# A change to a kernel

A Trainium2 kernel in raw Bass. Each change is traced through the code before it is run; then its result is given, and at the end why.

## The inputs

The reference program's inputs, by name, type and shape:

~~~text
L0_attn_x: float32 [16, 512, 128]
L0_attn_W_kv: float32 [128, 32]
L0_attn_g_kv: float32 [32]
L0_attn_W_kdec: float32 [32, 128]
L0_attn_W_vdec: float32 [32, 128]
L0_attn_W_q: float32 [128, 64]
L0_attn_W_qdec: float32 [64, 128]
L0_attn_W_krope: float32 [128, 512]
L0_attn_W_qrope: float32 [64, 512]
L0_attn_W_o: float32 [128, 128]
L0_ffn_router_w: float32 [16, 128]
L0_ffn_correction_bias: float32 [16]
L0_ffn_gate_w: float32 [16, 128, 32]
L0_ffn_up_w: float32 [16, 128, 32]
L0_ffn_down_w: float32 [16, 32, 128]
L0_ffn_shared_gate_w: float32 [256, 128]
L0_ffn_shared_up_w: float32 [256, 128]
L0_ffn_shared_down_w: float32 [128, 256]
~~~

## The kernel

This version passes the check below. Parts that the changes do not touch are left out, as marked.

~~~python
import concourse.bass as bass
from concourse import mybir
from contextlib import ExitStack
B, T, C = 16, 512, 128
NH, HD, RD = 16, 8, 32
FD = HD + RD
QR, KR = 64, 32
E, NG, HE = 16, 4, 32
EG = E // NG
TOPG, TOPK = 2, 4
HS = 256
P = 128
NT = T // P
RMS_EPS, LN_EPS = 1e-6, 1e-5
BH = P // FD
FR = BH * FD
SLOTS = (2 * NH + BH - 1) // BH * BH
FB = SLOTS // BH
HG = 4
GROUPS = NH // HG
PAIRS = NH // 2
SCALE = 1.0 / float(FD) ** 0.5
HIDDEN = -1e30
SLOT = 32
VW = HD + 1
PS = 5
MAX_STEPS = (((0, 3, 0),), ((0, 2, 0), (0, 0, 384)), ((1, 3, 0),), ((1, 2, 0), (1, 0, 384)),
             ((0, 1, 0), (1, 1, 256)))
EXP_STEPS = (((0, 0, 0),), ((0, 1, 0), (0, 3, 384)), ((1, 0, 0),), ((1, 1, 0), (1, 3, 384)),
             ((0, 2, 0), (1, 2, 256)))
SB = PS * PAIRS
HALVES = 2
CHUNKS = 6
AHEAD = 13
def steady_steps():
    at = [[] for _ in range(SB)]
    def put(step, *item):
        at[step].append(item)
# ... lines 39 to 71 left out
STEADY = steady_steps()
ITEMS = {phase: [item for item in STEADY if item[1] in batches] for phase, batches in
         (("before", (1,)), ("first", (0, 1)), ("steady", (-1, 0, 1)), ("last", (-1, 0)), ("after", (-1,)))}
SCRATCH = ("turn_x", "latents", "k_rope", "q_rope", "contents", "features", "turn_heads",
           "project_out", "turn_x1", "logits")
SCRATCH_BANKS = (2, 3)
def scratch_uses(b, phase):
    def uses(p):
        return [item for item in ITEMS[p] if item[0] in SCRATCH]
    n0, n1, n2, n3 = (len(uses(p)) // 2 for p in ("before", "first", "steady", "last"))
    start = {"before": 0, "first": n0, "steady": n2 * (b - 1) + (n0 + n1), "last": n0 + n1 + n2 * (B - 2),
             "after": n0 + n1 + n2 * (B - 2) + n3}[phase]
    return {item: (n % 2, start + (n // 2 + 1)) for n, item in enumerate(uses(phase))}
def slots_of(n, i, half):
    heads = [h for h in range(NH * half // HALVES, NH * (half + 1) // HALVES) if (n * NH + h) % BH == i]
    return heads[0], heads[-1] + 1, (n * NH + heads[0]) // BH, (n * NH + heads[-1]) // BH + 1
STACKED = 16 * CHUNKS * BH
def after(engine, semaphore, value):
    if not isinstance(value, int) or value > 0:
        engine.wait_ge(semaphore, value)
def mla_moe_kernel(nc, x, w_qkv, w_kvdec, g_kv, w_qdec, w_krope, w_qrope, w_o, router, bias,
                   gate, up, down, sgate, sup, sdown, cos, sin, out, x1_dram, x1t_dram, cw_dram):
    f32, f32r, bf16 = mybir.dt.float32, mybir.dt.float32r, mybir.dt.bfloat16
    ALU, ACT, AX = mybir.AluOpType, mybir.ActivationFunctionType, mybir.AxisListType
    ctx = ExitStack()
    def sb(name, shape, dt=f32):
        return ctx.enter_context(nc.sbuf_tensor(name, shape, dt))
    def sem(name):
        return ctx.enter_context(nc.semaphore(name))
    with ctx:
# ... lines 102 to 113 left out
        ident = sb("ident", [P, P])
# ... lines 115 to 117 left out
        mhalf = sb("mhalf", [P, NT])
        tick = sb("tick", [P, 2])
# ... lines 120 to 126 left out
        feat = sb("feat", [P, 2, SLOTS, FD])
        turned = [sb("tk", [P, NH, RD]), sb("tq", [P, NH, RD])]
        hi = sb("hi", [P, FB, T], f32r)
        lo = sb("lo", [P, FB, T], f32r)
# ... lines 131 to 140 left out
        st6 = sb("st6", [P, NT, 6])
        mv = sb("mv", [P, NT, 2])
        ve = sb("ve", [P, NT])
        rstd = sb("rstd", [P, NT])
# ... lines 145 to 159 left out
        psum = ctx.enter_context(nc.psum_tensor("psum", [P, 8, T], f32))
# ... lines 161 to 163 left out
        CONSTS = 9
# ... lines 165 to 193 left out
        s_cw = sem("expert_weights_ready")
# ... lines 195 to 198 left out
        FE = E * HE
        FH = FE + HS
        HB = FH // P
        arena = probs[:, :, :, :].rearrange("p a s t -> p (a s t)")
        taken = [0]
        def view(size):
            taken[0] += size
            return arena[:, taken[0] - size:taken[0]]
        wge, wue, wsh, wdn = view(FE), view(FE), view(2 * HS), view(FH)
        xd = [view(NT * C).rearrange("p (n d) -> p n d", n=NT) for _ in range(2)]
        xdt = [view(T) for _ in range(2)]
        cwd = [view(NT * E).rearrange("p (n e) -> p n e", n=NT) for _ in range(2)]
        act_out = [view(FH) for _ in range(2)]
        hid = [view(FH) for _ in range(2)]
        hidt = [view(FH).rearrange("p (k t) -> p k t", k=HB) for _ in range(2)]
        zd = [view(NT * C).rearrange("p (n d) -> p n d", n=NT) for _ in range(2)]
        yd = [v[:, :, :] for v in (xn, x1)]
        s_we = sem("expert_matrices_loaded")
        s_dx = [sem(f"chunk_loaded{q}") for q in range(2)]
        s_g = sem("gates_made")
        s_u = sem("hidden_made")
        s_act = sem("gates_activated")
        s_hid = sem("hidden_multiplied")
        s_hw = sem("hidden_weighted")
        s_ht = sem("hidden_transposed")
        s_hta = sem("hidden_copied_by_scalar")
        s_htv = sem("hidden_copied_by_vector")
        s_yd = sem("down_projected")
        s_zd = sem("residual_added")
        s_vd = sem("chunk_variance_ready")
        s_rd = sem("chunk_rstd_ready")
        s_od = sem("chunk_normalised")
        s_out = [sem(f"chunk_stored{q}") for q in range(2)]
        s_dvd = sem("dve_chain_of_experts")
        block = ctx.enter_context(nc.Block())
        @block.sync
        def _(sp):
            for dst, src in ((wqkv[:, :], w_qkv), (wkvd[QR:QR + KR, 0:2 * P], w_kvdec), (gkv[QR:QR + KR, :], g_kv),
# ... lines 237 to 240 left out
                             (sin_sb[:, :, :], sin.rearrange("(n p) d -> p n d", p=P))):
                sp.dma_start(dst, src).then_inc(s_w, 16)
            def attend(b, phase):
                use = scratch_uses(b, phase)
                for item in ITEMS[phase]:
                    kind, d, u, k = item
                    c = b + d
                    if kind == "load_x":
                        after(sp, s_qct, c)
                        sp.dma_start(xn[:, :, :], x[c].rearrange("(n p) d -> p n d", p=P)).then_inc(s_x, 16)
                    elif kind == "load_residual":
                        after(sp, s_x1, NT * c)
                        sp.dma_start(xr[:, :, :], x[c].rearrange("(n p) d -> p n d", p=P)).then_inc(s_xr, 16)
                    elif kind == "stack":
                        if k == 0:
                            if u == 0:
                                n, made = use[("features", 1, NT - 1, 2)]
                                after(sp, s_read[n], made)
                            after(sp, s_exp, SB * c - (SB // 2 if u == 0 else 0))
                        n, part = k // 3, k % 3
                        stack, source = ((ks, (hi, lo, hi)), (qs, (hi, hi, lo)))[n]
                        for i in range(BH):
                            h0, h1, f0, f1 = slots_of(n, i, u)
                            sp.dma_start(stack[part * FD:part * FD + FD, h0:h1:BH, :].bitcast(f32),
                                         source[part][i * FD:i * FD + FD, f0:f1, :].bitcast(f32)).then_inc(s_stk[u], 16)
                    elif kind == "rows":
                        after(sp, s_mh, GROUPS * c + u + 1)
                        after(sp, s_ml, GROUPS * c + u + 1)
                        for n in range(2):
                            sp.dma_start(qs[3 * FD + n:3 * FD + n + 1, HG * u:HG * u + HG, :].bitcast(f32),
                                         rows[:, 0, n, :].bitcast(f32)).then_inc(s_row[u], 16)
                    elif kind == "turn_x1":
                        after(sp, s_x1, NT * c + NT)
                        sp.dma_start(x1_dram[c].rearrange("(n p) d -> p n d", p=P), x1[:, :, :]).then_inc(s_kept, 16)
                    elif kind == "logits":
                        n, made = use[("turn_x1", -1, 0, 0)]
                        after(sp, s_read[n], made)
                        sp.dma_start(x1t_dram[c], x1t[:, :]).then_inc(s_keptt, 16)
                    elif kind == "route" and u == 6:
                        after(sp, s_cw, c + 1)
                        sp.dma_start(cw_dram[c], cw[:, :, :].rearrange("p n e -> p (n e)")).then_inc(s_keptw, 16)
            attend(-1, "before")
            attend(0, "first")
# ... lines 284 to 291 left out
            for dst, src in ((wge, gate), (wue, up), (wsh[:, 0:HS], sgate), (wsh[:, HS:], sup),
                             (wdn[:, 0:FE].rearrange("p (k c) -> p k c", c=C), down.rearrange("(k p) c -> p k c", p=P)),
                             (wdn[:, FE:].rearrange("p (k c) -> p k c", c=C), sdown.rearrange("(k p) c -> p k c", p=P))):
                sp.dma_start(dst, src).then_inc(s_we, 16)
            with sp.Fori(0, B // 2) as i:
                for q in range(2):
                    b = 2 * i + q
                    sp.wait_ge(s_u, NT * 2 * i)
                    sp.wait_ge(s_zd, NT * 2 * i)
                    sp.dma_start(xd[q], x1_dram[b].rearrange("(n p) d -> p n d", p=P)).then_inc(s_dx[q], 16)
                    sp.dma_start(xdt[q], x1t_dram[b]).then_inc(s_dx[q], 16)
                    sp.dma_start(cwd[q].rearrange("p n e -> p (n e)"), cw_dram[b]).then_inc(s_dx[q], 16)
                for q in range(2):
                    b = 2 * i + q
                    sp.wait_ge(s_od, NT * b + NT)
                    sp.dma_start(out[b].rearrange("(n p) d -> p n d", p=P), yd[q]).then_inc(s_out[q], 16)
            for q in range(2):
                sp.wait_ge(s_out[q], 16 * (B // 2))
        @block.gpsimd
        def _(pool):
            pool.memset(ident[:, :], 0.0).then_inc(s_zero, 1)
            pool.memset(identb[:, :], 0.0).then_inc(s_zero, 1)
            pool.memset(maskb[:, :], 0.0).then_inc(s_zero, 1)
            pool.memset(lower[:, :, :], 0.0).then_inc(s_zero, 1)
            pool.memset(feat[:, :, 2 * NH:, :], 0.0).then_inc(s_zero, 1)
            pool.memset(ones[:, :], 1.0).then_inc(s_const, 1)
            pool.memset(mhalf[:, :], -0.5).then_inc(s_const, 1)
            pool.wait_ge(s_zero, 5)
            for m in (ident, identb):
                pool.affine_select(out=m[:, :], in_=m[:, :], compare_op=ALU.not_equal, fill=1.0, base=0,
                                   pattern=[[-1, P]], channel_multiplier=1).then_inc(s_const, 1)
            pool.affine_select(out=maskb[:, :], in_=maskb[:, :], compare_op=ALU.is_ge, fill=HIDDEN, base=0,
                               pattern=[[-1, P]], channel_multiplier=1).then_inc(s_const, 1)
            pool.affine_select(out=lower[:, :, :], in_=lower[:, :, :], compare_op=ALU.is_ge, fill=1.0, base=0,
                               pattern=[[-1, E], [1, E]], channel_multiplier=0).then_inc(s_const, 1)
            def attend(b, phase):
                use = scratch_uses(b, phase)
                for item in ITEMS[phase]:
                    kind, d, u, k = item
                    c = b + d
                    if kind == "contents":
                        if u == 0:
                            after(pool, s_va, c)
                        after(pool, s_ms, NT * c + u + 1)
                        pool.tensor_tensor(out=rr[:, u:u + 1], in0=ms[:, u:u + 1], in1=mhalf[:, 0:1],
                                           op=ALU.pow).then_inc(s_rr, 1)
                    elif kind in ("k_rope", "q_rope"):
                        n = kind == "q_rope"
                        bank, made = use[item]
                        after(pool, s_read[bank], made)
                        rope = feat[:, u % 2, NH * n:NH * n + NH, HD:]
                        pool.tensor_tensor(out=rope, in0=rope, in1=turned[n][:, :, :], op=ALU.add).then_inc(s_rope, 1)
                    elif kind == "values":
                        after(pool, s_pv, GROUPS * c)
                        after(pool, s_vn, NT * c + NT)
                        pool.tensor_tensor(out=va[:, :, 0:NH * VW].rearrange("p n (h d) -> p n h d", h=NH)[:, :, :, 0:HD],
                                           in0=vn[:, :, :, :], in1=rr[:, :].unsqueeze(2).unsqueeze(3).to_broadcast([P, NT, NH, HD]),
                                           op=ALU.mult).then_inc(s_va, 1)
                    elif kind == "exp" and k == PS - 1:
                        after(pool, s_msk, 3 * (PAIRS * c + u))
                        after(pool, s_exp, PS * (PAIRS * c + u) + PS)
                        pool.tensor_tensor(out=tick[:, 1:2], in0=mhalf[:, 0:1], in1=mhalf[:, 0:1], op=ALU.add)
                        at = probs[:, (u // 2) % 2, :, :]
                        s = PS * (u % 2)
                        for part in (at[:, s:s + 4, 0:P], at[:, s + 1:s + 4:2, 3 * P:4 * P],
                                     at[:, s + 4, :].rearrange("p (a c) -> p a c", a=2)[:, :, 0:P]):
                            pool.affine_select(out=part, in_=part, compare_op=ALU.is_ge, fill=0.0, base=0,
                                               pattern=[[0, part.shape[1]], [1, P]],
                                               channel_multiplier=-1).then_inc(s_msk, 1)
                    elif kind == "x1":
                        after(pool, s_var, c + 1)
                        pool.tensor_tensor(out=rstd[:, :], in0=ve[:, :], in1=mhalf[:, :], op=ALU.pow).then_inc(s_rstd, 1)
            attend(-1, "before")
            attend(0, "first")
# ... lines 366 to 369 left out
            with pool.Fori(0, B // 2) as i:
                for q in range(2):
                    pool.wait_ge(s_dx[q], 48 * i + 48)
                    for t in range(NT):
                        n = NT * (2 * i + q) + t
                        pool.wait_ge(s_hid, 2 * n + 2)
                        h = hid[t % 2][:, 0:FE].rearrange("p (e k) -> p e k", e=E)
                        pool.tensor_tensor(out=h, in0=h, in1=cwd[q][:, t, :].unsqueeze(2).to_broadcast([P, E, HE]),
                                           op=ALU.mult).then_inc(s_hw, 1)
                    pool.wait_ge(s_vd, 2 * i + q + 1)
                    pool.tensor_tensor(out=rstd[:, :], in0=ve[:, :], in1=mhalf[:, :], op=ALU.pow).then_inc(s_rd, 1)
        @block.scalar
        def _(act):
            act.wait_ge(s_const, CONSTS)
            def attend(b, phase):
                use = scratch_uses(b, phase)
                for item in ITEMS[phase]:
                    kind, d, u, k = item
                    c = b + d
                    if item in use:
                        n, made = use[item]
                        bank = psum[:, SCRATCH_BANKS[n], :]
                    if kind == "turn_x":
                        after(act, s_made[n], made)
                        act.activation(xt[:, :], bank, ACT.Copy).then_inc(s_read[n], 1)
                    elif kind == "latents":
                        after(act, s_made[n], made)
                        act.activation(qct[:, :], bank[0:QR + KR, :], ACT.Copy).then_inc(s_qct, 1)
                        act.activation(sq[:, :], bank[0:QR + KR, :], ACT.Square).then_inc(s_read[n], 1)
                    elif kind == "contents":
                        after(act, s_va, c)
                        after(act, s_rr, NT * c + u + 1)
                        parts = bank[:, 0:3 * P].rearrange("p (n h d) -> p n h d", n=3, h=NH)
                        act.activation(vn[:, u, :, :], parts[:, 2, :, :], ACT.Copy).then_inc(s_vn, 1)
                        act.activation(feat[:, u % 2, NH:2 * NH, 0:HD], parts[:, 0, :, :], ACT.Copy)
                        act.activation(feat[:, u % 2, 0:NH, 0:HD], parts[:, 1, :, :], ACT.Copy,
                                       scale=rr[:, u:u + 1]).then_inc(s_read[n], 1)
                    elif kind == "features":
                        if u == 0 and k == 0:
                            for half in range(HALVES):
                                after(act, s_stk[half], STACKED * c)
                        after(act, s_made[n], made)
                        f0, f1 = 4 * k, min(4 * k + 4, FB)
                        act.activation(hi[0:FR, f0:f1, u * P:u * P + P],
                                       bank[0:FR, 0:(f1 - f0) * P].rearrange("p (f t) -> p f t", t=P),
                                       ACT.Copy).then_inc(s_hi, 1)
                    elif kind == "exp":
                        m = PS * u + k
                        if m % (2 * PS) == 0:
                            after(act, s_pv, GROUPS * c + u // 2 - 1)
                        after(act, s_st, SB * c + m + 1)
                        act.activation(probs[:, (u // 2) % 2, PS * (u % 2) + k, :], psum[:, 4 + m % 2, :], ACT.Exp,
                                       scale=SCALE).then_inc(s_exp, 1)
                    elif kind == "rows":
                        after(act, s_row[(u - 1) % GROUPS], 32 * c + 32 if u else 32 * c)
                        after(act, s_nmt, GROUPS * c + u + 1)
                        act.activation(rows[:, 0, 0, :], psum[0:HG, 7, :], ACT.Copy).then_inc(s_mh, 1)
                    elif kind == "pv":
                        after(act, s_otr, GROUPS * c + u)
                        after(act, s_pv, GROUPS * c + u + 1)
                        act.activation(ot[:, :], psum[:, 6, :], ACT.Copy).then_inc(s_oc, 1)
                    elif kind == "turn_heads":
                        after(act, s_keptt, 16 * c)
                        after(act, s_made[n], made)
                        act.activation(ont[:, :], bank, ACT.Copy).then_inc(s_read[n], 1)
                    elif kind == "turn_x1":
                        after(act, s_made[n], made)
                        act.activation(x1t[:, :], bank, ACT.Copy).then_inc(s_read[n], 1)
                    elif kind == "logits":
                        after(act, s_cw, c)
                        after(act, s_made[n], made)
                        act.activation(sc[:, :, :], bank[:, 0:NT * E].rearrange("p (n e) -> p n e", n=NT), ACT.Exp,
                                       scale=-1.0).then_inc(s_read[n], 1)
# ... lines 443 to 448 left out
            def copy_hidden(n, t):
                act.wait_ge(s_ht, n + 1)
                act.activation(hidt[t % 2][:, 0:4, :], psum[:, 6, :].rearrange("p (k t) -> p k t", k=4),
                               ACT.Copy).then_inc(s_hta, 1)
            with act.Fori(0, B // 2) as i:
                for m in range(2 * NT):
                    n = 2 * NT * i + m
                    p = m % 2
                    act.wait_ge(s_g, n + 1)
                    act.wait_ge(s_hid, 2 * (n - 1) if m >= 2 else 2 * NT * 2 * i)
                    act.activation(act_out[p][:, 0:FE], psum[:, 3 * p, :], ACT.Silu).then_inc(s_act, 1)
                    if m:
                        copy_hidden(n - 1, m - 1)
                    act.wait_ge(s_u, n + 1)
                    act.activation(act_out[p][:, FE:FH], psum[:, 3 * p + 2, 0:HS], ACT.Silu).then_inc(s_act, 1)
                copy_hidden(2 * NT * i + 2 * NT - 1, 2 * NT - 1)
        @block.vector
        def _(dve):
# ... lines 467 to 469 left out
            dve.tensor_scalar(wkvg[QR:QR + KR, :], wkvd[QR:QR + KR, 0:2 * P], gkv[QR:QR + KR, 0:1], None,
                              ALU.mult).then_inc(s_const, 1)
            LINKS = 37
            def attend(b, phase):
                use = scratch_uses(b, phase)
                linked = [0]
                def link(ins):
                    linked[0] += 1
                    ins.then_inc(s_dve, 1)
                    after(dve, s_dve, LINKS * (b - 1) + linked[0])
                def ranks(out_, mine, other, gt, eq, low):
                    dve.tensor_tensor(gt, other, mine, ALU.is_gt)
                    link(dve.tensor_tensor(eq, other, mine, ALU.is_equal))
                    link(dve.tensor_tensor(eq, eq, low, ALU.mult))
                    link(dve.tensor_tensor(gt, gt, eq, ALU.add))
                    link(dve.tensor_reduce(out_, gt, AX.X, ALU.add))
                for item in ITEMS[phase]:
# ... lines 487 to 491 left out
                    if kind in ("k_rope", "q_rope"):
# ... lines 493 to 496 left out
                        H = RD // 2
# ... lines 498 to 594 left out
                    elif kind == "route":
# ... lines 596 to 601 left out
                        dve.tensor_tensor(cw[:, :, :], rank[:, :, :], wsum[:, 1, :].unsqueeze(2).to_broadcast([P, NT, E]),
                                          ALU.mult).then_inc(s_cw, 1)
                assert linked[0] in (0, LINKS)
            attend(-1, "before")
# ... lines 606 to 610 left out
            DLINKS = 4
            with dve.Fori(0, B // 2) as i:
                linkd = [0]
                def linkx(ins):
                    linkd[0] += 1
                    ins.then_inc(s_dvd, 1)
                    dve.wait_ge(s_dvd, DLINKS * i + linkd[0])
                def down_out(m):
                    n, q, t = 2 * NT * i + m, m // NT, m % NT
                    dve.wait_ge(s_ht, n + 1)
                    dve.tensor_copy(hidt[m % 2][:, 4:HB, :],
                                    psum[:, 7, 0:HS].rearrange("p (k t) -> p k t", k=HB - 4)).then_inc(s_htv, 1)
                    dve.wait_ge(s_yd, n + 1)
                    dve.tensor_tensor(zd[q][:, t, :], psum[:, 7, HS:HS + C], xd[q][:, t, :], ALU.add).then_inc(s_zd, 1)
                def norm(q):
                    b = 2 * i + q
                    dve.wait_ge(s_zd, NT * b + NT)
                    for t in range(NT):
                        a = dve.bn_stats(st6[:, t, :], zd[q][:, t, :])
                    linkx(a)
                    dve.tensor_copy(tick[:, 0:1], mhalf[:, 0:1])
                    for t in range(NT):
                        a = dve.bn_aggr(mv[:, t, :], st6[:, t, :])
                    linkx(a)
                    dve.tensor_scalar(ve[:, :].unsqueeze(2), mv[:, :, 1:2], LN_EPS, None, ALU.add).then_inc(s_vd, 1)
                    dve.wait_ge(s_rd, b + 1)
                    dve.wait_ge(s_out[q], 16 * i)
                    for t in range(NT):
                        dve.tensor_scalar(yd[q][:, t, :], zd[q][:, t, :], mv[:, t, 0:1], rstd[:, t:t + 1],
                                          ALU.subtract, ALU.mult).then_inc(s_od, 1)
                for m in range(2 * NT):
                    n, p = 2 * NT * i + m, m % 2
                    if m % NT == 0:
                        dve.wait_ge(s_dx[m // NT], 48 * i + 48)
                    if m:
                        down_out(m - 1)
                    dve.wait_ge(s_ht, n - 1 if m >= 2 else 2 * NT * i)
                    for c in range(2):
                        dve.wait_ge(s_act, 2 * n + c + 1)
                        dve.wait_ge(s_u, n + 1)
                        a, b_, src = ((0, FE, psum[:, 3 * p + 1, :]), (FE, FH, psum[:, 3 * p + 2, HS:]))[c]
                        dve.tensor_tensor(hid[p][:, a:b_], src, act_out[p][:, a:b_], ALU.mult).then_inc(s_hid, 1)
                    if m == NT:
                        norm(0)
                down_out(2 * NT - 1)
                norm(1)
                assert linkd[0] == DLINKS
        @block.tensor
        def _(pe):
            pe.wait_ge(s_w, 16 * 11)
            pe.wait_ge(s_const, CONSTS)
            def attend(b, phase):
                use = scratch_uses(b, phase)
                def wait_use(item):
                    after(pe, s_read[use[item][0]], use[item][1])
                for item in ITEMS[phase]:
# ... lines 667 to 781 left out
            pe.wait_ge(s_we, 16 * 6)
            pe.wait_ge(s_mxr, SB * B)
            pe.wait_ge(s_exp, SB * B)
            pe.wait_ge(s_on, GROUPS * B)
            pe.wait_ge(s_cw, B)
            def gates(i, m):
                q, t, p = m // NT, m % NT, m % 2
                if t == 0:
                    pe.wait_ge(s_dx[q], 48 * i + 48)
                pe.wait_ge(s_hid, 2 * (2 * NT * i + m - 1) if m >= 2 else 2 * 2 * NT * i)
                pe.matmul(psum[:, 3 * p, :], xdt[q][:, t * P:t * P + P], wge, start=True, stop=True).then_inc(s_g, 1)
            def ups(m):
                q, t, p = m // NT, m % NT, m % 2
                pe.matmul(psum[:, 3 * p + 1, :], xdt[q][:, t * P:t * P + P], wue, start=True, stop=True)
                pe.matmul(psum[:, 3 * p + 2, :], xdt[q][:, t * P:t * P + P], wsh, start=True, stop=True).then_inc(s_u, 1)
            with pe.Fori(0, B // 2) as i:
                gates(i, 0)
                ups(0)
                for m in range(2 * NT):
                    n, p = 2 * NT * i + m, m % 2
                    pe.wait_ge(s_hw, n + 1)
                    pe.wait_ge(s_hta, n)
                    pe.wait_ge(s_zd, n)
                    for k in range(HB):
                        a = pe.transpose(psum[:, 6 + k // 4, (k % 4) * P:(k % 4) * P + P],
                                         hid[p][:, k * P:k * P + P], ident[:, :])
                    a.then_inc(s_ht, 1)
                    if m + 1 < 2 * NT:
                        gates(i, m + 1)
                    pe.wait_ge(s_hta, n + 1)
                    pe.wait_ge(s_htv, n + 1)
                    for k in range(HB):
                        a = pe.matmul(psum[:, 7, HS:HS + C], hidt[p][:, k, :], wdn[:, k * C:k * C + C],
                                      start=k == 0, stop=k == HB - 1)
                    a.then_inc(s_yd, 1)
                    if m + 1 < 2 * NT:
                        ups(m + 1)
def kernel(**inputs):
    import numpy as _np
    import concourse.bacc as _bacc
    from concourse import mybir as _mybir
    from concourse.bass_utils import run_bass_kernel_spmd as _run
    f = {k.split("_", 2)[2]: _np.asarray(v) for k, v in inputs.items() if k.startswith("L0_ffn")}
    a = {k.split("_", 2)[2]: _np.asarray(v) for k, v in inputs.items() if k.startswith("L0_attn")}
    inv_freq = 1.0 / 10000.0 ** (_np.arange(0, RD, 2, dtype=_np.float32) / RD)
    freqs = _np.outer(_np.arange(T, dtype=_np.float32), inv_freq)
    emb = _np.concatenate([freqs, freqs], -1)
    sign = _np.where(_np.arange(RD) < RD // 2, -1.0, 1.0)
    arrays = {
        "x": a["x"],
        "w_qkv": _np.concatenate([a["W_q"], a["W_kv"]], 1),
        "w_kvdec": _np.concatenate([a["W_kdec"], a["W_vdec"]], 1),
        "g_kv": a["g_kv"].reshape(KR, 1),
        "w_qdec": a["W_qdec"],
        "w_krope": a["W_krope"],
        "w_qrope": a["W_qrope"],
        "w_o": a["W_o"],
        "router": f["router_w"].T,
        "bias": f["correction_bias"],
        "gate": f["gate_w"].transpose(1, 0, 2).reshape(C, E * HE),
        "up": f["up_w"].transpose(1, 0, 2).reshape(C, E * HE),
        "down": f["down_w"].reshape(E * HE, C),
        "sgate": f["shared_gate_w"].T,
        "sup": f["shared_up_w"].T,
        "sdown": f["shared_down_w"].T,
        "cos": _np.cos(emb).astype(_np.float32),
        "sin": (_np.sin(emb) * sign).astype(_np.float32),
    }
    nc = _bacc.Bacc("TRN2", target_bir_lowering=False, num_devices=1)
    f32 = _mybir.dt.float32
    sent, args = {}, []
    for name, v in arrays.items():
        sent["in_" + name] = _np.ascontiguousarray(v)
        args.append(nc.dram_tensor("in_" + name, v.shape, f32, kind="ExternalInput").ap())
    args.append(nc.dram_tensor("out_0", (B, T, C), f32, kind="ExternalOutput").ap())
    args.append(nc.dram_tensor("x1_kept", (B, T, C), f32, kind="Internal").ap())
    args.append(nc.dram_tensor("x1t_kept", (B, C, T), f32, kind="Internal").ap())
    args.append(nc.dram_tensor("weights_kept", (B, P, NT * E), f32, kind="Internal").ap())
    mla_moe_kernel(nc, *args)
    r = _run(nc, [sent], core_ids=[0])
    return r.results[0]["out_0"]
~~~

## The check

Each version is built for the chip and then run in the instruction-level simulator with its race detector on. The run must end, and the outputs must be finite and agree with the reference within bounds. A version can fail by a data race, a semaphore race, a deadlock, NaN or inf, wrong values, a read of memory that it has not written, or a refusal by the build. The simulator fills memory that was never written with NaN and refuses most reads of bytes that still belong to an earlier tile. The race detector takes semaphore waits and drains, with what follows from them, as order. Queue order serves between TensorE's matmuls and transposes, except in the row-tile case below; on another engine it does not order a compute instruction's write after an earlier compute instruction's read, whatever the distance. It also counts as data races, when nothing orders them, two engines on one PSUM bank and 32-partition quadrant, reads included; two matmuls from different row tiles of one tiling mode into one bank and quadrant; and two Pool instructions in which different Q7 cores both read or both write the same 16 partitions, the cores being counted from each operand's start partition. A wait on an engine's compute instruction covers its earlier compute instructions. Most reads of SBUF or PSUM bytes last written under another tensor's name are refused, padding included.

## Change 1, to the kernel above

~~~diff
--- before.py
+++ after.py
@@ -86,6 +86,23 @@
     heads = [h for h in range(NH * half // HALVES, NH * (half + 1) // HALVES) if (n * NH + h) % BH == i]
     return heads[0], heads[-1] + 1, (n * NH + heads[0]) // BH, (n * NH + heads[-1]) // BH + 1
 STACKED = 16 * CHUNKS * BH
+FE = E * HE
+FH = FE + HS
+HB = FH // P
+ROUTED = FE // P
+def chunk_items():
+    items = []
+    for n, block in enumerate([*range(ROUTED, HB), *range(ROUTED)]):
+        items.append(("hidden", n, block))
+        if n >= HB - NT:
+            items.append(("down", n - (HB - NT), 0))
+        if n == 3:
+            items.append(("split", 0, 0))
+    items.append(("norm", 0, 0))
+    return items
+CHUNK_ITEMS = chunk_items()
+def count_of(c):
+    return c // 2 + 1
 def after(engine, semaphore, value):
     if not isinstance(value, int) or value > 0:
         engine.wait_ge(semaphore, value)
@@ -196,34 +213,44 @@
         s_keptt = sem("x1t_stored")
         s_keptw = sem("expert_weights_stored")
         s_dve = sem("dve_chain")
-        FE = E * HE
-        FH = FE + HS
-        HB = FH // P
         arena = probs[:, :, :, :].rearrange("p a s t -> p (a s t)")
         taken = [0]
         def view(size):
             taken[0] += size
             return arena[:, taken[0] - size:taken[0]]
-        wge, wue, wsh, wdn = view(FE), view(FE), view(2 * HS), view(FH)
+        w_in, wdn = view(3 * T).rearrange("p (n d) -> p n d", n=3), view(FH)
         xd = [view(NT * C).rearrange("p (n d) -> p n d", n=NT) for _ in range(2)]
         xdt = [view(T) for _ in range(2)]
         cwd = [view(NT * E).rearrange("p (n e) -> p n e", n=NT) for _ in range(2)]
-        act_out = [view(FH) for _ in range(2)]
-        hid = [view(FH) for _ in range(2)]
-        hidt = [view(FH).rearrange("p (k t) -> p k t", k=HB) for _ in range(2)]
-        zd = [view(NT * C).rearrange("p (n d) -> p n d", n=NT) for _ in range(2)]
+        act_out = [view(T) for _ in range(2)]
+        spare = feat[:, :, :, :].rearrange("p a s d -> p (a s d)")
+        hid = [view(T) for _ in range(9)] + [spare[:, n * T:n * T + T] for n in range(3)]
+        hid = [hid[0:HB], hid[HB:2 * HB]]
+        picks = spare[0:E, 3 * T:4 * T]
+        zd = [v[:, :, :].rearrange("p h d -> p (h d)").rearrange("p (n d) -> p n d", n=NT) for v in turned]
         yd = [v[:, :, :] for v in (xn, x1)]
+        w_hi, w_lo = hi[:, 0:3, :], lo[:, 0:3, :]
+        x_hi, x_lo = ([v[:, 3 + q, :] for q in range(2)] for v in (hi, lo))
+        cw_hi, cw_lo = ([v[0:E, 5 + q, :] for q in range(2)] for v in (hi, lo))
+        picks_r = hi[0:E, 7, :]
         s_we = sem("expert_matrices_loaded")
-        s_dx = [sem(f"chunk_loaded{q}") for q in range(2)]
+        s_pick = sem("picks_made")
+        s_wh = sem("expert_matrices_high")
+        s_wl = sem("expert_matrices_low")
+        s_dxt = [sem(f"chunk_x1t_loaded{q}") for q in range(2)]
+        s_dx = [sem(f"chunk_x1_loaded{q}") for q in range(2)]
+        s_xh = sem("chunk_high_ready")
+        s_xl = sem("chunk_low_ready")
+        s_ct = sem("chunk_weights_transposed")
+        s_ch = sem("chunk_weights_high")
+        s_cl = sem("chunk_weights_low")
         s_g = sem("gates_made")
-        s_u = sem("hidden_made")
+        s_u = sem("ups_made")
+        s_cb = sem("weights_spread")
         s_act = sem("gates_activated")
-        s_hid = sem("hidden_multiplied")
-        s_hw = sem("hidden_weighted")
-        s_ht = sem("hidden_transposed")
-        s_hta = sem("hidden_copied_by_scalar")
-        s_htv = sem("hidden_copied_by_vector")
-        s_yd = sem("down_projected")
+        s_hu = sem("hidden_multiplied")
+        s_hid = sem("hidden_weighted")
+        s_dn = sem("down_projected")
         s_zd = sem("residual_added")
         s_vd = sem("chunk_variance_ready")
         s_rd = sem("chunk_rstd_ready")
@@ -289,22 +316,30 @@
             sp.wait_ge(s_keptt, 16 * B)
             sp.wait_ge(s_keptw, 16 * B)
             sp.wait_ge(s_pv, GROUPS * B)
-            for dst, src in ((wge, gate), (wue, up), (wsh[:, 0:HS], sgate), (wsh[:, HS:], sup),
+            for dst, src in ((w_in[:, 0, :], gate), (w_in[:, 1, :], up), (w_in[:, 2, 0:HS], sgate), (w_in[:, 2, HS:], sup),
                              (wdn[:, 0:FE].rearrange("p (k c) -> p k c", c=C), down.rearrange("(k p) c -> p k c", p=P)),
                              (wdn[:, FE:].rearrange("p (k c) -> p k c", c=C), sdown.rearrange("(k p) c -> p k c", p=P))):
                 sp.dma_start(dst, src).then_inc(s_we, 16)
-            with sp.Fori(0, B // 2) as i:
-                for q in range(2):
-                    b = 2 * i + q
-                    sp.wait_ge(s_u, NT * 2 * i)
-                    sp.wait_ge(s_zd, NT * 2 * i)
-                    sp.dma_start(xd[q], x1_dram[b].rearrange("(n p) d -> p n d", p=P)).then_inc(s_dx[q], 16)
-                    sp.dma_start(xdt[q], x1t_dram[b]).then_inc(s_dx[q], 16)
-                    sp.dma_start(cwd[q].rearrange("p n e -> p (n e)"), cw_dram[b]).then_inc(s_dx[q], 16)
-                for q in range(2):
-                    b = 2 * i + q
-                    sp.wait_ge(s_od, NT * b + NT)
-                    sp.dma_start(out[b].rearrange("(n p) d -> p n d", p=P), yd[q]).then_inc(s_out[q], 16)
+            def chunk(c, q):
+                if not isinstance(c, int) or c + 1 < B:
+                    after(sp, s_u, HB * c)
+                    after(sp, s_ct, c)
+                    sp.dma_start(xdt[1 - q], x1t_dram[c + 1]).then_inc(s_dxt[1 - q], 16)
+                    sp.dma_start(cwd[1 - q].rearrange("p n e -> p (n e)"), cw_dram[c + 1]).then_inc(s_dxt[1 - q], 16)
+                    after(sp, s_zd, c)
+                    sp.dma_start(xd[1 - q], x1_dram[c + 1].rearrange("(n p) d -> p n d", p=P)).then_inc(s_dx[1 - q], 16)
+                if not isinstance(c, int) or c >= 1:
+                    after(sp, s_od, NT * c)
+                    sp.dma_start(out[c - 1].rearrange("(n p) d -> p n d", p=P), yd[1 - q]).then_inc(s_out[1 - q], 16)
+            chunk(-1, 1)
+            chunk(0, 0)
+            chunk(1, 1)
+            with sp.Fori(1, B // 2 - 1) as i:
+                chunk(2 * i, 0)
+                chunk(2 * i + 1, 1)
+            chunk(B - 2, 0)
+            chunk(B - 1, 1)
+            chunk(B, 0)
             for q in range(2):
                 sp.wait_ge(s_out[q], 16 * (B // 2))
         @block.gpsimd
@@ -367,17 +402,27 @@
                 attend(b, "steady")
             attend(B - 1, "last")
             attend(B, "after")
-            with pool.Fori(0, B // 2) as i:
-                for q in range(2):
-                    pool.wait_ge(s_dx[q], 48 * i + 48)
-                    for t in range(NT):
-                        n = NT * (2 * i + q) + t
-                        pool.wait_ge(s_hid, 2 * n + 2)
-                        h = hid[t % 2][:, 0:FE].rearrange("p (e k) -> p e k", e=E)
-                        pool.tensor_tensor(out=h, in0=h, in1=cwd[q][:, t, :].unsqueeze(2).to_broadcast([P, E, HE]),
-                                           op=ALU.mult).then_inc(s_hw, 1)
-                    pool.wait_ge(s_vd, 2 * i + q + 1)
+            pool.wait_ge(s_cw, B)
+            pool.memset(picks, 1.0).then_inc(s_pick, 1)
+            pool.wait_ge(s_pick, 1)
+            pool.affine_select(out=picks, in_=picks, compare_op=ALU.is_ge, fill=0.0, base=0,
+                               pattern=[[1, FE]], channel_multiplier=-HE).then_inc(s_pick, 1)
+            pool.wait_ge(s_pick, 2)
+            pool.affine_select(out=picks, in_=picks, compare_op=ALU.is_ge, fill=0.0, base=HE - 1,
+                               pattern=[[-1, FE]], channel_multiplier=HE).then_inc(s_pick, 1)
+            def chunk(c, q):
+                if not isinstance(c, int) or c >= 1:
+                    after(pool, s_vd, c)
                     pool.tensor_tensor(out=rstd[:, :], in0=ve[:, :], in1=mhalf[:, :], op=ALU.pow).then_inc(s_rd, 1)
+            chunk(-1, 1)
+            chunk(0, 0)
+            chunk(1, 1)
+            with pool.Fori(1, B // 2 - 1) as i:
+                chunk(2 * i, 0)
+                chunk(2 * i + 1, 1)
+            chunk(B - 2, 0)
+            chunk(B - 1, 1)
+            chunk(B, 0)
         @block.scalar
         def _(act):
             act.wait_ge(s_const, CONSTS)
@@ -446,22 +491,31 @@
                 attend(b, "steady")
             attend(B - 1, "last")
             attend(B, "after")
-            def copy_hidden(n, t):
-                act.wait_ge(s_ht, n + 1)
-                act.activation(hidt[t % 2][:, 0:4, :], psum[:, 6, :].rearrange("p (k t) -> p k t", k=4),
-                               ACT.Copy).then_inc(s_hta, 1)
-            with act.Fori(0, B // 2) as i:
-                for m in range(2 * NT):
-                    n = 2 * NT * i + m
-                    p = m % 2
-                    act.wait_ge(s_g, n + 1)
-                    act.wait_ge(s_hid, 2 * (n - 1) if m >= 2 else 2 * NT * 2 * i)
-                    act.activation(act_out[p][:, 0:FE], psum[:, 3 * p, :], ACT.Silu).then_inc(s_act, 1)
-                    if m:
-                        copy_hidden(n - 1, m - 1)
-                    act.wait_ge(s_u, n + 1)
-                    act.activation(act_out[p][:, FE:FH], psum[:, 3 * p + 2, 0:HS], ACT.Silu).then_inc(s_act, 1)
-                copy_hidden(2 * NT * i + 2 * NT - 1, 2 * NT - 1)
+            act.wait_ge(s_we, 16 * 6)
+            act.activation(w_hi, w_in, ACT.Copy).then_inc(s_wh, 1)
+            act.wait_ge(s_pick, 3)
+            act.activation(picks_r, picks, ACT.Copy).then_inc(s_wh, 1)
+            def chunk(c, q):
+                for kind, n, block in CHUNK_ITEMS:
+                    if kind == "split" and (not isinstance(c, int) or c + 1 < B):
+                        after(act, s_dxt[1 - q], 32 * count_of(c + 1))
+                        after(act, s_u, HB * c)
+                        act.activation(x_hi[1 - q], xdt[1 - q], ACT.Copy).then_inc(s_xh, 1)
+                        after(act, s_ct, c + 2)
+                        act.activation(cw_hi[1 - q], psum[0:E, 5, :], ACT.Copy).then_inc(s_ch, 1)
+                    elif kind == "hidden" and (not isinstance(c, int) or 0 <= c < B):
+                        after(act, s_hu, HB * c + n - 1)
+                        after(act, s_g, HB * c + n + 1)
+                        act.activation(act_out[n % 2], psum[:, n % 2, :], ACT.Silu).then_inc(s_act, 1)
+            chunk(-1, 1)
+            chunk(0, 0)
+            chunk(1, 1)
+            with act.Fori(1, B // 2 - 1) as i:
+                chunk(2 * i, 0)
+                chunk(2 * i + 1, 1)
+            chunk(B - 2, 0)
+            chunk(B - 1, 1)
+            chunk(B, 0)
         @block.vector
         def _(dve):
             dve.memset(ks[96:P, :, :].bitcast(f32), 1.0).then_inc(s_const, 1)
@@ -608,53 +662,57 @@
                 attend(b, "steady")
             attend(B - 1, "last")
             attend(B, "after")
-            DLINKS = 4
-            with dve.Fori(0, B // 2) as i:
-                linkd = [0]
-                def linkx(ins):
-                    linkd[0] += 1
+            dve.wait_ge(s_wh, 1)
+            dve.tensor_tensor(w_lo, w_in, w_hi.bitcast(f32), ALU.subtract).then_inc(s_wl, 1)
+            DLINKS = 2
+            def chunk(c, q):
+                def link(ins, n):
                     ins.then_inc(s_dvd, 1)
-                    dve.wait_ge(s_dvd, DLINKS * i + linkd[0])
-                def down_out(m):
-                    n, q, t = 2 * NT * i + m, m // NT, m % NT
-                    dve.wait_ge(s_ht, n + 1)
-                    dve.tensor_copy(hidt[m % 2][:, 4:HB, :],
-                                    psum[:, 7, 0:HS].rearrange("p (k t) -> p k t", k=HB - 4)).then_inc(s_htv, 1)
-                    dve.wait_ge(s_yd, n + 1)
-                    dve.tensor_tensor(zd[q][:, t, :], psum[:, 7, HS:HS + C], xd[q][:, t, :], ALU.add).then_inc(s_zd, 1)
-                def norm(q):
-                    b = 2 * i + q
-                    dve.wait_ge(s_zd, NT * b + NT)
-                    for t in range(NT):
-                        a = dve.bn_stats(st6[:, t, :], zd[q][:, t, :])
-                    linkx(a)
-                    dve.tensor_copy(tick[:, 0:1], mhalf[:, 0:1])
-                    for t in range(NT):
-                        a = dve.bn_aggr(mv[:, t, :], st6[:, t, :])
-                    linkx(a)
-                    dve.tensor_scalar(ve[:, :].unsqueeze(2), mv[:, :, 1:2], LN_EPS, None, ALU.add).then_inc(s_vd, 1)
-                    dve.wait_ge(s_rd, b + 1)
-                    dve.wait_ge(s_out[q], 16 * i)
-                    for t in range(NT):
-                        dve.tensor_scalar(yd[q][:, t, :], zd[q][:, t, :], mv[:, t, 0:1], rstd[:, t:t + 1],
-                                          ALU.subtract, ALU.mult).then_inc(s_od, 1)
-                for m in range(2 * NT):
-                    n, p = 2 * NT * i + m, m % 2
-                    if m % NT == 0:
-                        dve.wait_ge(s_dx[m // NT], 48 * i + 48)
-                    if m:
-                        down_out(m - 1)
-                    dve.wait_ge(s_ht, n - 1 if m >= 2 else 2 * NT * i)
-                    for c in range(2):
-                        dve.wait_ge(s_act, 2 * n + c + 1)
-                        dve.wait_ge(s_u, n + 1)
-                        a, b_, src = ((0, FE, psum[:, 3 * p + 1, :]), (FE, FH, psum[:, 3 * p + 2, HS:]))[c]
-                        dve.tensor_tensor(hid[p][:, a:b_], src, act_out[p][:, a:b_], ALU.mult).then_inc(s_hid, 1)
-                    if m == NT:
-                        norm(0)
-                down_out(2 * NT - 1)
-                norm(1)
-                assert linkd[0] == DLINKS
+                    after(dve, s_dvd, DLINKS * (c - 1) + n)
+                for kind, n, block in CHUNK_ITEMS:
+                    if kind == "split" and (not isinstance(c, int) or c + 1 < B):
+                        after(dve, s_xh, c + 2)
+                        dve.tensor_tensor(x_lo[1 - q], xdt[1 - q], x_hi[1 - q].bitcast(f32), ALU.subtract).then_inc(s_xl, 1)
+                        after(dve, s_ch, c + 2)
+                        dve.tensor_tensor(cw_lo[1 - q], psum[0:E, 5, :], cw_hi[1 - q].bitcast(f32),
+                                          ALU.subtract).then_inc(s_cl, 1)
+                    elif kind == "hidden" and (not isinstance(c, int) or 0 <= c < B):
+                        after(dve, s_act, HB * c + n + 1)
+                        after(dve, s_u, HB * c + n + 1)
+                        h = hid[q][block]
+                        dve.tensor_tensor(h, psum[:, 2 + n % 2, :], act_out[n % 2], ALU.mult).then_inc(s_hu, 1)
+                        if block < ROUTED:
+                            after(dve, s_hu, HB * c + n + 1)
+                            after(dve, s_cb, ROUTED * c + block + 1)
+                            dve.tensor_tensor(h, psum[:, 4 + block % 2, :], h, ALU.mult).then_inc(s_hid, 1)
+                    elif kind == "norm" and (not isinstance(c, int) or c >= 1):
+                        after(dve, s_dx[1 - q], 16 * count_of(c - 1))
+                        after(dve, s_dn, NT * c)
+                        dve.tensor_tensor(zd[1 - q], psum[:, 6 + 1 - q, :].rearrange("p (n d) -> p n d", n=NT), xd[1 - q],
+                                          ALU.add).then_inc(s_zd, 1)
+                        after(dve, s_zd, c)
+                        for t in range(NT):
+                            a = dve.bn_stats(st6[:, t, :], zd[1 - q][:, t, :])
+                        link(a, 1)
+                        dve.tensor_copy(tick[:, 0:1], mhalf[:, 0:1])
+                        for t in range(NT):
+                            a = dve.bn_aggr(mv[:, t, :], st6[:, t, :])
+                        link(a, 2)
+                        dve.tensor_scalar(ve[:, :].unsqueeze(2), mv[:, :, 1:2], LN_EPS, None, ALU.add).then_inc(s_vd, 1)
+                        after(dve, s_out[1 - q], 16 * (count_of(c - 1) - 1))
+                        after(dve, s_rd, c)
+                        for t in range(NT):
+                            dve.tensor_scalar(yd[1 - q][:, t, :], zd[1 - q][:, t, :], mv[:, t, 0:1], rstd[:, t:t + 1],
+                                              ALU.subtract, ALU.mult).then_inc(s_od, 1)
+            chunk(-1, 1)
+            chunk(0, 0)
+            chunk(1, 1)
+            with dve.Fori(1, B // 2 - 1) as i:
+                chunk(2 * i, 0)
+                chunk(2 * i + 1, 1)
+            chunk(B - 2, 0)
+            chunk(B - 1, 1)
+            chunk(B, 0)
         @block.tensor
         def _(pe):
             pe.wait_ge(s_w, 16 * 11)
@@ -779,43 +837,63 @@
                 attend(b, "steady")
             attend(B - 1, "last")
             attend(B, "after")
-            pe.wait_ge(s_we, 16 * 6)
             pe.wait_ge(s_mxr, SB * B)
             pe.wait_ge(s_exp, SB * B)
             pe.wait_ge(s_on, GROUPS * B)
             pe.wait_ge(s_cw, B)
-            def gates(i, m):
-                q, t, p = m // NT, m % NT, m % 2
-                if t == 0:
-                    pe.wait_ge(s_dx[q], 48 * i + 48)
-                pe.wait_ge(s_hid, 2 * (2 * NT * i + m - 1) if m >= 2 else 2 * 2 * NT * i)
-                pe.matmul(psum[:, 3 * p, :], xdt[q][:, t * P:t * P + P], wge, start=True, stop=True).then_inc(s_g, 1)
-            def ups(m):
-                q, t, p = m // NT, m % NT, m % 2
-                pe.matmul(psum[:, 3 * p + 1, :], xdt[q][:, t * P:t * P + P], wue, start=True, stop=True)
-                pe.matmul(psum[:, 3 * p + 2, :], xdt[q][:, t * P:t * P + P], wsh, start=True, stop=True).then_inc(s_u, 1)
-            with pe.Fori(0, B // 2) as i:
-                gates(i, 0)
-                ups(0)
-                for m in range(2 * NT):
-                    n, p = 2 * NT * i + m, m % 2
-                    pe.wait_ge(s_hw, n + 1)
-                    pe.wait_ge(s_hta, n)
-                    pe.wait_ge(s_zd, n)
-                    for k in range(HB):
-                        a = pe.transpose(psum[:, 6 + k // 4, (k % 4) * P:(k % 4) * P + P],
-                                         hid[p][:, k * P:k * P + P], ident[:, :])
-                    a.then_inc(s_ht, 1)
-                    if m + 1 < 2 * NT:
-                        gates(i, m + 1)
-                    pe.wait_ge(s_hta, n + 1)
-                    pe.wait_ge(s_htv, n + 1)
-                    for k in range(HB):
-                        a = pe.matmul(psum[:, 7, HS:HS + C], hidt[p][:, k, :], wdn[:, k * C:k * C + C],
-                                      start=k == 0, stop=k == HB - 1)
-                    a.then_inc(s_yd, 1)
-                    if m + 1 < 2 * NT:
-                        ups(m + 1)
+            pe.wait_ge(s_we, 16 * 6)
+            pe.wait_ge(s_wl, 1)
+            pe.wait_ge(s_wh, 2)
+            def split_product(dst, cols, q):
+                which, at = cols // T, slice(cols % T, cols % T + P)
+                pe.matmul(dst, w_hi[:, which, at], x_hi[q], start=True, stop=False)
+                pe.matmul(dst, w_hi[:, which, at], x_lo[q], start=False, stop=False)
+                return pe.matmul(dst, w_lo[:, which, at], x_hi[q], start=False, stop=True)
+            def chunk(c, q):
+                for kind, n, block in CHUNK_ITEMS:
+                    if kind == "split" and (not isinstance(c, int) or c + 1 < B):
+                        after(pe, s_dxt[1 - q], 32 * count_of(c + 1))
+                        after(pe, s_hid, ROUTED * c)
+                        for t in range(NT):
+                            a = pe.transpose(psum[0:E, 5, t * P:t * P + P], cwd[1 - q][:, t, :], ident[:, :])
+                        a.then_inc(s_ct, 1)
+                    elif kind == "hidden" and (not isinstance(c, int) or 0 <= c < B):
+                        if n == 0:
+                            after(pe, s_xl, c + 1)
+                        at = block * P if block < ROUTED else 2 * T + (block - ROUTED) * P
+                        step = T if block < ROUTED else HS
+                        after(pe, s_act, HB * c + n - 1)
+                        split_product(psum[:, n % 2, :], at, q).then_inc(s_g, 1)
+                        after(pe, s_hu, HB * c + n - 1)
+                        split_product(psum[:, 2 + n % 2, :], at + step, q).then_inc(s_u, 1)
+                        if block < ROUTED:
+                            if block == 0:
+                                after(pe, s_cl, c + 1)
+                            after(pe, s_hid, ROUTED * c + block - 1)
+                            if block == 1:
+                                after(pe, s_cl, c + 2 if not isinstance(c, int) else min(c + 2, B))
+                            cols = slice(block * P, block * P + P)
+                            dst = psum[:, 4 + block % 2, :]
+                            pe.matmul(dst, picks_r[:, cols], cw_hi[q], start=True, stop=False)
+                            pe.matmul(dst, picks_r[:, cols], cw_lo[q], start=False, stop=True).then_inc(s_cb, 1)
+                    elif kind == "down" and (not isinstance(c, int) or c >= 1):
+                        if n == 0:
+                            after(pe, s_hu, HB * c)
+                            after(pe, s_hid, ROUTED * c)
+                            after(pe, s_zd, c - 2)
+                        for k in range(HB):
+                            a = pe.matmul(psum[:, 6 + 1 - q, n * P:n * P + P], hid[1 - q][k][:, n * P:n * P + P],
+                                          wdn[:, k * C:k * C + C], start=k == 0, stop=k == HB - 1)
+                        a.then_inc(s_dn, 1)
+            chunk(-1, 1)
+            chunk(0, 0)
+            chunk(1, 1)
+            with pe.Fori(1, B // 2 - 1) as i:
+                chunk(2 * i, 0)
+                chunk(2 * i + 1, 1)
+            chunk(B - 2, 0)
+            chunk(B - 1, 1)
+            chunk(B, 0)
 def kernel(**inputs):
     import numpy as _np
     import concourse.bacc as _bacc
~~~

### Trace

1. The diff in order.
- Module level: FE=512, FH=768, HB=6, ROUTED=4, `chunk_items()`, `count_of`.
- Views: `w_in`, `wdn`, `xd`, `xdt`, `cwd`, `act_out` and nine `hid` tiles in the probs arena; three `hid` tiles and `picks` in feat; `zd` over tk/tq; high and low parts in `hi` and `lo`. New semaphores include s_pick, s_dxt, s_ct, s_ch, s_cl, s_cb, s_hu, s_dn.
- sync: loads chunk c+1 and stores chunk c-1.
- gpsimd: builds `picks`; the rstd power runs per chunk.
- scalar: rounds weights, x and cw; Silu from banks 0/1.
- vector: low parts, hidden products, norm.
- tensor: split products into banks 0-3, cw transposes into bank 5, spread weights into banks 4/5, down products into banks 6/7.

2. Space. The arena takes 1536 + 768 + 1024 + 1024 + 128 + 1024 + 4608 = 10112 elements. The old views took 2304 + 1024 + 1024 + 128 + 1536·3 + 1024 = 10112, so the total is unchanged. feat has 2·33·40 = 2640 elements per partition (BH=3, SLOTS=33), and the spare views use 2048. `hi` and `lo` have FB=11 slots and index 7 is the highest used. tk and tq hold 16·32 = 512 = NT·C. All fit, each under its own tensor's name.

3. Does `picks` overwrite something still in use? Pool waits `s_cw, B`; the last route on DVE follows the last logits on PE, which follow the last feature transposes. Elements 1536:2048 are apart from the three hid tiles at 0:1536. The two selects keep j ≥ 32p and j ≤ 32p+31, each waiting on s_pick for the previous one. That closes.

4. Is `w_hi` safe to write into `hi`? ACT waits `s_we, 16 * 6`; sync issues those loads after `s_pv, GROUPS * B`, which follows every score and hence every stacking DMA. `w_lo` waits `s_wh, 1`. PE waits s_wl 1 and s_wh 2 before the first product, so weights and picks_r are written first. That closes.

5. Run `chunk_items()` by hand. The block order is [4, 5, 0, 1, 2, 3] for n = 0..5, and `if n >= HB - NT` means n ≥ 2. The list is: hidden(0,4), hidden(1,5), hidden(2,0), down 0, hidden(3,1), down 1, split, hidden(4,2), down 2, hidden(5,3), down 3, norm. So the split stands after the hidden item of block 1.

6. Prologue, chunk(-1, 1). Only the split is live, since hidden needs 0 ≤ c and down and norm need c ≥ 1.
- Sync loads x1t and cw of chunk 0 into q=0, raising s_dxt[0] to 32.
- PE waits `32 * count_of(0)` = 32; bank 5 is free because s_exp was waited on. It transposes and sets s_ct = 1.
- ACT: the s_dxt wait is met, x_hi gives s_xh = 1, `after(act, s_ct, c + 2)` needs 1, cw_hi gives s_ch = 1.
- DVE: x_lo gives s_xl = 1, cw_lo gives s_cl = 1.
The prologue ends with s_ct = s_ch = s_cl = 1.

7. chunk(0, 0) on PE.
- n=0, block 4: s_xl ≥ 1 holds. Columns 1024 and 1280 give `which` = 2, offsets 0 and 256. Banks 0 and 2; s_g = 1, s_u = 1.
- n=1, block 5: banks 1 and 3; s_g = 2, s_u = 2.
- n=2, block 0: waits s_act ≥ 1 and s_hu ≥ 1, both reachable. Then `after(pe, s_cl, c + 1)` needs 1, which holds; the spread goes to bank 4, s_cb = 1. down is off for c = 0.
- n=3, block 1: waits s_act ≥ 2 and s_hu ≥ 2, reachable; s_g = 4, s_u = 4. `after(pe, s_hid, ROUTED * c + block - 1)` is 0, no wait. Then `after(pe, s_cl, c + 2 if not isinstance(c, int) else min(c + 2, B))` needs min(2, 16) = 2.

8. Who raises s_cl to 2? The sole increment is on the DVE subtraction into `cw_lo[1 - q]`, in the split item. Its second execution is in chunk 0's split, after `after(dve, s_ch, c + 2)` = 2. s_ch = 2 comes from ACT in chunk 0's split, after `after(act, s_ct, c + 2)` = 2. s_ct = 2 comes from `a.then_inc(s_ct, 1)` on PE's transposes in chunk 0's split. By step 5 that item follows hidden(3,1) on PE's own stream. PE therefore stands at a wait that only its own later instructions can lead to.

9. Could another engine break the cycle? ACT finishes its n=3 Silu (s_g 4 is there, s_hu 2 suffices) and stops at s_ct ≥ 2. DVE performs n=3's product, then waits `s_cb` ≥ block + 1 = 2; the spread for block 1 lies behind PE's wait. Even with s_cb given, DVE would next need s_ch 2. Sync has the loads of chunk 1 issued and those of chunk 2 stop at s_u ≥ 6, while PE is at 4. Pool in chunk 1 waits s_vd ≥ 1, which norm has not produced. Nothing else touches s_cl or s_ct. The wait is never met, on any schedule. The Trainium skill's hang page names an unsatisfiable set of semaphore waits as a usual cause of a kernel hang.

10. Does the TensorE reorder help? The Trainium skill's TensorE page says only LDWEIGHTS is pulled ahead of in-flight matmuls, while matmuls stay in program order. A transpose is a matmul, so the later transposes do not overtake the wait.

11. Is there an earlier race before that point? Gate bank n%2 is rewritten after s_act of n-2, up bank after s_hu of n-2, act_out after s_hu of n-2. DVE's in-place weighting waits s_hu for its own product. x_lo reads xdt and x_hi after s_xh, and ACT itself follows the s_dxt wait. cw_lo reads bank 5 after s_ch, ACT's read being finished by then. cwd is refilled only after s_ct. DVE's first write of a hid tile follows s_act and s_u, hence PE's end of attention. None found.

12. Remaining places. The split's bank 5 transposes wait only `s_hid, ROUTED * c`, which would not cover DVE's read of block 1's spread in the same chunk; that place lies behind the hang. Both waits fit a split placed ahead of block 1, whereas `n == 3` puts it behind. `count_of` with a loop variable uses `//`, whose support the printed lines do not settle; the loop chunks also carry the same impossible s_cl wait.

13. Weighing. The certain fault is PE's wait for s_cl ≥ 2 at block 1 of chunk 0, met on every schedule before any chunk is stored. The bank 5 ordering gap ranks behind it, unreachable. The forecast is a deadlock.

Verdict before the run: it deadlocks (chance of passing: 3 in 100).

### Result

The version deadlocked.

~~~text
DeadlockException: Deadlock detected!
simulate(): machine quiescent with 45 timeline(s) still parked — deadlock:
  core 0 I-1464: parked on SemWait { wait: SyncWait { sync_type: semaphore, id: 153, ant_name: Some("chunk_weights_transposed"), wait_mode: sem_ge_imm, wait_value: Some(2), wait_reg: None }, receive_overhead_ns: 8 }
  core 0 I-2842: parked on SemWait { wait: SyncWait { sync_type: semaphore, id: 158, ant_name: Some("weights_spread"), wait_mode: sem_ge_imm, wait_value: Some(2), wait_reg: None }, receive_overhead_ns: 7 }
  core 0 I-323: parked on SemWait { wait: SyncWait { sync_type: semaphore, id: 157, ant_name: Some("ups_made"), wait_mode: sem_ge_imm, wait_value: Some(6), wait_reg: None }, receive_overhead_ns: 0 }
  core 0 I-5125: parked on SemWait { wait: SyncWait { sync_type: semaphore, id: 155, ant_name: Some("chunk_weights_low"), wait_mode: sem_ge_imm, wait_value: Some(2), wait_reg: None }, receive_overhead_ns: 29 }
[cut]
~~~

## Trying a fix

Steps 8 and 9 found this. In the message, which is cut, PE is I-5125 (`chunk_weights_low` 2), ACT I-1464 (`chunk_weights_transposed` 2), DVE I-2842 (`weights_spread` 2) and sync I-323 (`ups_made` 6). A repair must put the split between blocks 0 and 1; its position in `chunk_items()` serves every engine.

~~~diff
--- before.py
+++ after.py
@@ -97,5 +97,5 @@
         if n >= HB - NT:
             items.append(("down", n - (HB - NT), 0))
-        if n == 3:
+        if n == 2:
             items.append(("split", 0, 0))
     items.append(("norm", 0, 0))
~~~

The split's transposes now need only `s_hid` at `ROUTED * c`, so `s_ct`, `s_ch` and `s_cl` reach c + 2 before PE's block 1 wait. Bank 5 passes from block 3 of the earlier chunk to the transposes, then to block 1's spread, each covered, which also closes the gap of step 12. No count or space changes. The risk is a second fault in the pipeline after chunk 0, which the first run never reached. Chance of passing: 88 in 100.

The patched version passed the check.

The run confirms the patch under the check, not on a chip, and it cures the fault. PE, ACT and DVE now do the split before block 1's work. The forecast's "now need only `s_hid`" is false: the transposes also wait on `s_dxt`. "A repair must put the split between blocks 0 and 1" is too strong: ahead of block 0 also precedes the wait. "Every engine" means PE, ACT and DVE.

## Why change 1 failed

The deciding rule is from the code: a wait that can be met only after instructions behind it on the same queue have run never ends. Before the change, Pool weighted the hidden values straight from `cwd`, with no transposes of `cwd` on PE, so no such wait stood there. The Trainium skill's hang page names unsatisfiable semaphore waits as a cause of hangs, so a chip would hang too (not run).

The trace in hindsight. The forecast of a deadlock was right. Steps 5 to 8 decided it: the item order, then the chain back to PE's own stream. These steps hold.

Step 12's doubt about `//` on a loop variable is settled as far as the build goes: the program reached the simulator, and the patched version passed with its loop chunks. Step 12's "wait only `s_hid, ROUTED * c`" is false as worded, since the transposes also wait on `s_dxt`; that wait does not cover DVE's read of bank 5 either, so the gap was real, but it lay behind the hang and did not run. The patched version lacks it, because block 1's spread of the same chunk now follows the transposes. Steps 3 and 4 rest on left-out attention lines for the order of the last stacking and feature work, and the deadlock itself does not depend on them.

To carry over. When a software-pipelined change adds a wait for the next chunk's value, find the item that raises that count and check that every link of its chain that runs on the waiting engine stands before the wait in that engine's own stream, using the item list expanded by hand.
